# A change to a kernel

A Trainium2 kernel in raw Bass. Each change is traced through the code before it is run; then its result is given, and at the end why.

## The inputs

From the reference program:

~~~python
kernel_name = 'mk_decoder_postln_d1_seqx_r8_d62d4e'
~~~

The reference program's inputs, by name, type and shape:

~~~text
x: float32 [64, 128, 128]
ctx_768: float32 [64, 77, 96]
L0_attn_attention_mask: float32 [4, 128]
L0_attn_rel_embeddings: float32 [64, 128]
L0_attn_Wq: float32 [128, 128]
L0_attn_bq: float32 [128]
L0_attn_Wk: float32 [128, 128]
L0_attn_bk: float32 [128]
L0_attn_Wv: float32 [128, 128]
L0_attn_bv: float32 [128]
L0_attn_Wo: float32 [128, 128]
L0_attn_bo: float32 [128]
L0_attn_ln_scale: float32 [128]
L0_attn_ln_bias: float32 [128]
L0_xattn_W_d2v: float32 [128, 96]
L0_xattn_b_d2v: float32 [128]
L0_xattn_W_img: float32 [128, 128]
L0_xattn_b_img: float32 [128]
L0_xattn_W_txt: float32 [128, 128]
L0_xattn_b_txt: float32 [128]
L0_xattn_W_att0: float32 [64, 128]
L0_xattn_b_att0: float32 [64]
L0_xattn_W_att1: float32 [64, 128]
L0_xattn_b_att1: float32 [64]
L0_xattn_W_f1: float32 [512, 256]
L0_xattn_b_f1: float32 [512]
L0_xattn_W_f2: float32 [128, 512]
L0_xattn_b_f2: float32 [128]
L0_ffn_Wg: float32 [4, 128, 4]
L0_ffn_bg: float32 [4, 4]
L0_ffn_W1: float32 [4, 128, 512]
L0_ffn_b1: float32 [4, 512]
L0_ffn_W2: float32 [4, 512, 128]
L0_ffn_b2: float32 [4, 128]
~~~

## The kernel

This version passes the check below. Parts that the changes do not touch are left out, as marked.

~~~python
import math
from contextlib import ExitStack
import numpy as np
import concourse.bass as bass
from concourse import mybir
F32 = mybir.dt.float32
F16 = mybir.dt.float16
BF16 = mybir.dt.bfloat16
ALU = mybir.AluOpType
ACT = mybir.ActivationFunctionType
AX_X = mybir.AxisListType.X
AX_XY = mybir.AxisListType.XY
RMAX = bass.bass_isa.ReduceOp.max
P = 128
B, S, H = 64, 128, 128
NB = 4
NBLK = B // NB
TOK = NB * S
NH = 16
DH = H // NH
SPAN = 32
MAX_REL = 64
ATT_SCALE = -1.0 / math.sqrt(3.0 * DH)
HG = 4
UNITS = NB * NH // HG
UPB = NH // HG
NG = NH // HG
K3 = 3 * HG * DH
WIN = 2 * S - 1
ROWX = 2 * NG * 2 * NB
RPC = TOK // ROWX
CHUNKS = S // RPC
TILES = 4 * NG
# ... lines 34 to 43 stand in the diff
def by_dve(c):
    return sum(1 for k, f in DVE_CHUNKS if k <= c)
def row_x(kind, g, j, b):
    return ((kind * NG + g) * 2 + j) * NB + b
class Count:
    def __init__(self, sem, per, credit=0):
        self.sem, self.per, self.credit = sem, per, credit
    def at(self, i, n):
        return i * self.per + (n + self.credit)
def position_buckets():
    mid = SPAN // 2
    r = np.arange(-(S - 1), S)
    def bucket(rel):
        size = np.where(np.abs(rel) < mid, mid - 1, np.abs(rel)).astype(np.float64)
        log = np.ceil(np.round(np.log(size / mid) / math.log((MAX_REL - 1) / mid) * (mid - 1), 5)) + mid
        return np.where(size <= mid, size, log * np.sign(rel)).astype(int)
    c2p = np.clip(bucket(r) + SPAN, 0, 2 * SPAN - 1)
    p2c = np.clip(-bucket(-r) + SPAN, 0, 2 * SPAN - 1)
    return c2p, p2c
def runs(column):
    out, at = [], 0
# ... lines 65 to 69 left out
        at = end
    return out
def hold(eng, spare, sem, value):
    eng.wait_ge(sem, value)
    eng.sem_inc(spare, 1)
# ... lines 75 to 83 left out
def attention_stage(nc, held, dr, X):
    with ExitStack() as ctx:
        def sb(name, shape, dt=F32):
            return ctx.enter_context(nc.sbuf_tensor("a_" + name, shape, dt))
        def bank(name, dt=F32):
            return ctx.enter_context(nc.psum_tensor("a_" + name, [P, 512], dt))
        def sem(name):
            return held.enter_context(nc.semaphore("a_" + name))
        Wq, Wk, Wv, Wo = (sb(n, [P, H]) for n in ("Wq", "Wk", "Wv", "Wo"))
        bq, bk = sb("bq", [P, 1]), sb("bk", [P, 1])
        bkS = sb("bkS", [K3, NG])
        bv_all, bo_all, scale_all, bias_all = (sb(n, [P, H]) for n in ("bv_all", "bo_all", "scale_all", "bias_all"))
        ident = sb("ident", [P, P])
        half = sb("half", [P, NB])
        window = sb("window", [P, WIN], F16)
        table = sb("table", [P, NG, 2, 2, P], F16)
        low_rows = sb("low_rows", [P, 1])
        group_mask = sb("group_mask", [P, HG])
        XB = sb("XB", [P, NB, H])
        xT = sb("xT", [P, S, NB])
        QH, QL, KH, KL = (sb(n, [P, TOK], F16) for n in ("QH", "QL", "KH", "KL"))
        QN, KN = (sb(n, [P, NG, S, NB], F16) for n in ("QN", "KN"))
        QS = sb("QS", [P, NG, NB, S], F16)
        KD = sb("KD", [P, NG, HG, NB, S], F16)
        HM = sb("HM", [P, 2, TOK], F16)
# ... lines 109 to 115 stand in the diff
        ET = sb("ET", [P, 3, HG, S])
        rs = sb("rs", [P, 2, NH])
        On = sb("On", [P, 2, H])
        OT = sb("OT", [P, 2, S])
        XO, XL, R = (sb(n, [P, NB, H]) for n in ("XO", "XL", "R"))
        st = sb("st", [P, NB, 6])
        mv = sb("mv", [P, NB, 2])
        rstd = sb("rstd", [P, NB])
        flat = POS[:, :, :, :].rearrange("p f x r -> p (f x r)")
        rel, relT, pos = flat[0:2 * SPAN, 0:H], flat[:, 128:192], flat[:, 192:256]
        WkS = flat[:, 256:640].rearrange("p (g n) -> p g n", g=NG)
        PK = flat[0:K3, 640:896].rearrange("p (g n) -> p g n", g=NG)
        D = flat[0:K3, 896:1152].rearrange("p (g k n) -> p g k n", g=NG, k=2)
        c32 = flat[0:K3, 1152:1160].rearrange("p (k g) -> p k g", k=2)
        rows3 = flat[:, 1160:1172].rearrange("p (a g) -> p a g", a=3)
        col4 = flat[:, 1172:1300].rearrange("p (a n) -> p a n", a=4)
        onecol = flat[:, 1300:1332]
        term = flat[:, 1332:1335]
        flat16 = AB[:, :, :, :, :, :].rearrange("p s k g j b -> p (s k g j b)")
# ... lines 135 to 140 left out
        bG = [bank("G0"), bank("G1")]
        bS = [bank("S0"), bank("S1")]
        bE = [bank("E0"), bank("E1")]
        bO = bank("O")
        bM = bank("M")
        loaded, consts = sem("loaded"), sem("consts")
        tab_ps, tab, built = sem("tab_ps"), sem("tab"), sem("built")
        xb, xT_ps, xT_ok, v_ps, vn_ok, v_ok, kd_ok = (
            Count(sem(n), 1) for n in ("xb", "xT_ps", "xT_ok", "v_ps", "vn_ok", "v_ok", "kd_ok"))
        qk_ps, hi_ok, lo_ok = (Count(sem(n), 2) for n in ("qk_ps", "hi_ok", "lo_ok"))
        qn_in, kn_in = Count(sem("qn_in"), 16 * 3 * NG), Count(sem("kn_in"), 16 * 3 * NG)
        a_ps, hm_ok = Count(sem("a_ps"), TILES), Count(sem("hm_ok"), TILES)
        ab_ok = Count(sem("ab_ok"), TILES, credit=2)
        g_ps = Count(sem("g_ps"), CHUNKS)
        ga_ok = Count(sem("ga_ok"), len(ACT_CHUNKS))
        gd_ok = Count(sem("gd_ok"), len(DVE_CHUNKS))
        s_ps = Count(sem("s_ps"), UNITS)
        t_ok = Count(sem("t_ok"), UNITS, credit=2)
        p_ok = Count(sem("p_ok"), len(EARLY_MAX))
        e_ok = Count(sem("e_ok"), UNITS, credit=3)
# ... lines 161 to 166 stand in the diff
        ot_ok = Count(sem("ot_ok"), NB)
        w_ps = Count(sem("w_ps"), NB, credit=2)
        x_ok = Count(sem("x_ok"), 2)
        r_ok = Count(sem("r_ok"), 1, credit=1)
        link_s = Count(sem("link"), 7, credit=1)
        var_ok = Count(sem("var_ok"), 2)
        rstd_ok = Count(sem("rstd_ok"), 2)
        spare_pool, spare_dve, spare_sp = sem("spare_pool"), sem("spare_dve"), sem("spare_sp")
        block = ctx.enter_context(nc.Block())
        c2p_col, p2c_col = position_buckets()
        loads = [(dr["rel"], rel), (dr["Wk"], Wk[:, :]), (dr["bk"].rearrange("(p a) -> p a", a=1), bk[:, :])]
        loads += [(dr["bk"].rearrange("(g p) -> p g", g=NG), bkS[32 * a:32 * a + 32, :]) for a in range(3)]
        loads += [(dr["bq"].rearrange("(p a) -> p a", a=1), bq[:, :]), (dr["Wq"], Wq[:, :]), (dr["Wv"], Wv[:, :]),
                  (dr["bv"].rearrange("(a n) -> a n", a=1).to_broadcast([P, H]), bv_all[:, :])]
        late = [(dr["x"].rearrange("b s h -> s b h"), X[:, 0:B, :]), (dr["Wo"], Wo[:, :]),
                (dr["bo"].rearrange("(a n) -> a n", a=1).to_broadcast([P, H]), bo_all[:, :]),
                (dr["ln_scale"].rearrange("(a n) -> a n", a=1).to_broadcast([P, H]), scale_all[:, :]),
                (dr["ln_bias"].rearrange("(a n) -> a n", a=1).to_broadcast([P, H]), bias_all[:, :])]
        EARLY, LOADS = 16 * len(loads), 16 * (len(loads) + len(late))
        @block.sync
        def _(sp):
            def stack_queries(i, nxt):
                if nxt:
                    hold(sp, spare_sp, a_ps.sem, a_ps.at(i, TILES))
# ... lines 191 to 214 left out
        def _(pool):
# ... lines 216 to 226 left out
            def spread_keys(i, nxt):
                if nxt:
                    hold(pool, spare_pool, s_ps.sem, s_ps.at(i, UNITS))
# ... lines 230 to 232 left out
                for h in range(HG):
# ... lines 234 to 236 left out
            def values_out(i, nxt):
                if nxt:
                    hold(pool, spare_pool, pv.sem, pv.at(i, UNITS))
                hold(pool, spare_pool, vn_ok.sem, vn_ok.at(i, 1 + nxt))
                pool.tensor_copy(V[:, :, :, 0:DH], VN[:, :, :, :]).then_inc(v_ok.sem, 1)
            n = 2
            def const(ins):
                nonlocal n
                n += 1
                ins.then_inc(consts, 1)
                pool.wait_ge(consts, n)
            identity(pool, ident[:, :], P, consts, 0)
            const(pool.memset(rows3, 1.0))
            const(pool.memset(col4, 0.0))
            const(pool.affine_select(out=rows3, in_=rows3, compare_op=ALU.is_ge, fill=0.0, base=0,
                                     pattern=[[-32, 3], [-DH, HG]], channel_multiplier=1))
            const(pool.affine_select(out=rows3, in_=rows3, compare_op=ALU.is_ge, fill=0.0, base=DH - 1,
                                     pattern=[[32, 3], [DH, HG]], channel_multiplier=-1))
            const(pool.affine_select(out=col4, in_=col4, compare_op=ALU.not_equal, fill=1.0, base=0,
                                     pattern=[[-32, 4], [-1, 32]], channel_multiplier=1))
            const(pool.memset(term, 0.0))
            const(pool.affine_select(out=term[:, 2:3], in_=term[:, 2:3], compare_op=ALU.not_equal, fill=1.0,
                                     base=-(K3 + 1), pattern=[[0, 1]], channel_multiplier=1))
            const(pool.memset(term[32:64, 0:1], -1.0))
            const(pool.memset(term[64:96, 1:2], -1.0))
            const(pool.memset(low_rows[:, :], 0.0))
            const(pool.memset(low_rows[32:64, :], 1.0))
            const(pool.memset(low_rows[96:128, :], 1.0))
            const(pool.memset(PS, 0.0))
# ... lines 266 to 271 stand in the diff
            pool.wait_ge(loaded, LOADS)
            copy_block(0, 0)
            pool.wait_ge(built, BUILT)
            spread_keys(0, 0)
            values_out(0, 0)
            def power(i, n):
                pool.wait_ge(var_ok.sem, var_ok.at(i, n + 1))
                pool.tensor_tensor(rstd[:, :], rstd[:, :], half[:, :], ALU.pow).then_inc(rstd_ok.sem, 1)
            def take_max(i, u):
                hold(pool, spare_pool, t_ok.sem, t_ok.at(i, u + 1))
                pool.tensor_tensor(T[:, u % 3, :, :], T[:, u % 3, :, :],
                                   nm[:, u % 3, :].rearrange("p (h a) -> p h a", a=1).to_broadcast([P, HG, S]),
                                   ALU.subtract).then_inc(p_ok.sem, 1)
            def body(i, first=False, last=False):
                if not last:
                    copy_block(i, 1)
                if not first:
                    power(i - 1, 0)
                for u in range(UNITS):
# ... lines 291 to 305 left out
        def _(pe):
            def transposes(i, nxt):
# ... lines 308 to 310 left out
                for b in range(NB):
                    last = pe.transpose(bM[:, b * S:(b + 1) * S], XB[:, b, :], ident[:, :])
                last.then_inc(xT_ps.sem, 1)
            def project_qk(i, nxt):
                pe.wait_ge(xT_ok.sem, xT_ok.at(i, 1 + nxt))
                pe.matmul(bG[0][:, :], Wq[:, :], xT[:, ::-1, :], start=True, stop=True).then_inc(qk_ps.sem, 1)
                pe.matmul(bG[1][:, :], Wk[:, :], xT[:, :, :], start=True, stop=True).then_inc(qk_ps.sem, 1)
            def project_v(i, nxt):
                for b in range(NB):
                    last = pe.matmul(bM[:, b * S:(b + 1) * S], xT[:, :, b], Wv[:, :], start=True, stop=True)
                last.then_inc(v_ps.sem, 1)
            def bucket_tile(i, nxt, n):
                kind, g, j = n // (2 * NG), n // 2 % NG, n % 2
                if n < 2:
                    pe.wait_ge(lo_ok.sem, lo_ok.at(i, 2 * nxt + n + 1))
                else:
                    pe.wait_ge(ab_ok.sem, ab_ok.at(i, TILES * nxt + n - 1))
                if n == 0:
                    pe.wait_ge(qn_in.sem, qn_in.at(i, qn_in.per * (1 + nxt)))
                if n == 2 * NG:
                    pe.wait_ge(kn_in.sem, kn_in.at(i, kn_in.per * (1 + nxt)))
                pe.matmul(bG[n % 2][:, :], table[:, g, kind, j, :], (QN, KN)[kind][:, g, :, :],
                          start=True, stop=True).then_inc(a_ps.sem, 1)
            def position_chunk(i, nxt, c):
# ... lines 335 to 340 stand in the diff
                    pe.wait_ge(ga_ok.sem, ga_ok.at(i, ga_ok.per * nxt + by_act(c - 2)))
                    pe.wait_ge(gd_ok.sem, gd_ok.at(i, gd_ok.per * nxt + by_dve(c - 2)))
                for r in range(RPC):
                    at = c * RPC + r
                    for f in range(2):
                        last = pe.matmul(banks[f][:, r * ROWX:(r + 1) * ROWX], window[64 * f:64 * f + 64, at:at + S],
                                         AB[64 * f:64 * f + 64, at, :, :, :, :], start=True, stop=True)
                last.then_inc(g_ps.sem, 1)
            def scores(i, u):
                b, g = u // UPB, u % UPB
                pe.wait_ge(t_ok.sem, t_ok.at(i, u - 1))
                dst = bS[u % 2]
                pe.matmul(dst[:, :], QS[0:K3, g, b, :], KD[0:K3, g, :, b, :], start=True, stop=False,
                          skip_group_check=True)
                for h in range(HG):
                    last = pe.matmul(dst[:, h * S:(h + 1) * S], POS[:, h // 2, row_x(0, g, h % 2, b), :], ident[:, :],
                                     start=False, stop=h == HG - 1, is_transpose=True, skip_group_check=True)
# ... lines 358 to 378 stand in the diff
                if b == 0 and not last:
                    pe.wait_ge(vn_ok.sem, vn_ok.at(i, 2))
                if b == 0 and last:
                    pe.wait_ge(r_ok.sem, r_ok.at(i, 0))
                pe.transpose(bM[:, b * S:(b + 1) * S], On[:, b % 2, :], ident[:, :]).then_inc(ot_ps.sem, 1)
            def out_project(i, b):
                pe.wait_ge(ot_ok.sem, ot_ok.at(i, b + 1))
                pe.matmul(bM[:, b * H:(b + 1) * H], OT[:, b % 2, :], Wo[:, :], start=True, stop=True)\
                    .then_inc(w_ps.sem, 1)
            pe.wait_ge(consts, CONSTS)
# ... lines 389 to 394 stand in the diff
            transposes(0, 0)
            pe.wait_ge(tab, 2)
            pe.matmul(bO[:, 64:64 + 2 * SPAN], Wk[:, :], relT, start=True, stop=True)
            for g in range(NG):
                last = pe.matmul(bE[0][0:K3, g * 64:(g + 1) * 64], WkS[:, g, :], relT, start=True, stop=True)
            last.then_inc(tab_ps, 1)
            pe.wait_ge(tab, 5)
            project_qk(0, 0)
            project_v(0, 0)
            pe.wait_ge(tab, TAB)
            for n in range(2 * NG):
                kind, g = n // NG, n % NG
                last = pe.matmul((bS + bE)[n // 2][:, n % 2 * 256:n % 2 * 256 + 256], PS[:, kind, g, :],
                                 table[0:K3, g, kind, :, :], start=True, stop=True)
            last.then_inc(tab_ps, 1)
            pe.wait_ge(built, BUILT)
            for n in range(TILES):
                bucket_tile(0, 0, n)
            for c in range(CHUNKS):
                position_chunk(0, 0, c)
            def body(i, last=False):
                pe.wait_ge(ga_ok.sem, ga_ok.at(i, ga_ok.per))
                pe.wait_ge(gd_ok.sem, gd_ok.at(i, gd_ok.per))
                pe.wait_ge(kd_ok.sem, kd_ok.at(i, 1))
                for u in range(UNITS + TAIL):
                    if u < UNITS:
                        scores(i, u)
                    if 0 <= u - 2 < UNITS:
                        exp_transposes(i, u - 2)
                    if 0 <= u - 4 < UNITS:
                        weighted_values(i, u - 4)
                    if u == 0 and not last:
                        transposes(i, 1)
                    if u == 1 and not last:
                        project_qk(i, 1)
                    if u == 2 and not last:
                        project_v(i, 1)
# ... lines 432 to 441 stand in the diff
            body(0)
            with pe.Fori(1, NBLK - 1) as i:
                body(i)
            body(NBLK - 1, last=True)
        def spread_rows(banks, c, f):
            return (POS[:, f, :, c * RPC:(c + 1) * RPC],
                    banks[c % 2][f][:, :].rearrange("p (r x) -> p x r", x=ROWX))
        @block.scalar
        def _(act):
            def x_columns(i, nxt):
                act.wait_ge(xT_ps.sem, xT_ps.at(i, 1 + nxt))
                act.activation(xT[:, :, :].rearrange("p s b -> p b s"), bM[:, :].rearrange("p (b s) -> p b s", b=NB),
                               ACT.Copy).then_inc(xT_ok.sem, 1)
            def high_half(i, nxt, n):
                act.wait_ge(qk_ps.sem, qk_ps.at(i, 2 * nxt + n + 1))
                if nxt:
                    done = (qn_in, kn_in)[n]
                    act.wait_ge(done.sem, done.at(i, done.per))
                act.activation((QH, KH)[n][:, :], bG[n][:, :], ACT.Identity, bias=(bq, bk)[n][:, :])\
                    .then_inc(hi_ok.sem, 1)
            def high_rows(i, nxt, n):
                act.wait_ge(a_ps.sem, a_ps.at(i, TILES * nxt + n + 1))
                act.wait_ge(ab_ok.sem, ab_ok.at(i, TILES * nxt + n - 1))
                act.activation(HM[:, n % 2, :], bG[n % 2][:, :], ACT.Copy, scale=low_rows[:, :]).then_inc(hm_ok.sem, 1)
            def evacuate(i, nxt, c):
                if (c, 0) in ACT_CHUNKS or (c, 1) in ACT_CHUNKS:
                    act.wait_ge(g_ps.sem, g_ps.at(i, CHUNKS * nxt + c + 1))
                for f in range(2):
                    if (c, f) in ACT_CHUNKS:
                        dst, src = spread_rows((bG, bS), c, f)
                        act.activation(dst, src, ACT.Copy).then_inc(ga_ok.sem, 1)
            def exp_columns(i, w):
                act.wait_ge(et_ps.sem, et_ps.at(i, w + 1))
                act.wait_ge(pv.sem, pv.at(i, w - 2))
                act.activation(ET[:, w % 3, :, :], bE[w % 2][:, :], ACT.Copy).then_inc(et_ok.sem, 1)
            def exponentials(i, u):
                if u in EARLY_MAX:
                    act.wait_ge(p_ok.sem, p_ok.at(i, EARLY_MAX.index(u) + 1))
                else:
                    act.wait_ge(t_ok.sem, t_ok.at(i, u + 1))
                act.wait_ge(et_ps.sem, et_ps.at(i, u - 2))
                if u in EARLY_MAX:
                    act.activation(E[:, u % 3, :, :], T[:, u % 3, :, :], ACT.Exp, scale=-1.0).then_inc(e_ok.sem, 1)
                    return
                for h in range(HG):
# ... lines 487 to 492 stand in the diff
                act.activation(OT[:, b % 2, ::-1], bM[:, b * S:(b + 1) * S], ACT.Copy).then_inc(ot_ok.sem, 1)
            act.wait_ge(consts, CONSTS)
# ... lines 495 to 500 stand in the diff
                high_half(0, 0, n)
            for n in range(TILES):
                high_rows(0, 0, n)
            for c in range(CHUNKS):
                evacuate(0, 0, c)
            def body(i, last=False):
                for u in range(UNITS + TAIL):
                    if u == 0 and not last:
                        x_columns(i, 1)
                    if u == 1 and not last:
                        high_half(i, 1, 0)
                        high_half(i, 1, 1)
                    if 0 <= u - 3 < UNITS:
                        exp_columns(i, u - 3)
# ... lines 515 to 524 stand in the diff
                        for c in (2 * (u - UNITS), 2 * (u - UNITS) + 1):
                            evacuate(i, 1, c)
            body(0)
            with act.Fori(1, NBLK - 1) as i:
                body(i)
            body(NBLK - 1, last=True)
        @block.vector
        def _(dve):
            def low_half(i, nxt, n):
                dve.wait_ge(hi_ok.sem, hi_ok.at(i, 2 * nxt + n + 1))
                if nxt:
                    done = (qn_in, kn_in)[n]
                    dve.wait_ge(done.sem, done.at(i, done.per))
                dve.scalar_tensor_tensor((QL, KL)[n][:, :], bG[n][:, :], (bq, bk)[n][:, :], (QH, KH)[n][:, :],
                                         ALU.add, ALU.subtract).then_inc(lo_ok.sem, 1)
            def values_in(i, nxt):
                dve.wait_ge(v_ps.sem, v_ps.at(i, 1 + nxt))
                if nxt:
                    dve.wait_ge(v_ok.sem, v_ok.at(i, 1))
# ... lines 544 to 547 left out
            def split_rows(i, nxt, n):
                kind, g, j = n // (2 * NG), n // 2 % NG, n % 2
                dve.wait_ge(hm_ok.sem, hm_ok.at(i, TILES * nxt + n + 1))
                if n == 0 and nxt:
                    dve.wait_ge(g_ps.sem, g_ps.at(i, CHUNKS))
                dve.tensor_tensor(AB[:, :, kind, g, j, :], bG[n % 2][:, :].rearrange("p (s b) -> p s b", b=NB),
                                  HM[:, n % 2, :].rearrange("p (s b) -> p s b", b=NB), ALU.subtract)\
                    .then_inc(ab_ok.sem, 1)
            def evacuate(i, nxt, c):
                for f in range(2):
                    if (c, f) in DVE_CHUNKS:
                        dve.wait_ge(g_ps.sem, g_ps.at(i, CHUNKS * nxt + c + 1))
                        dst, src = spread_rows((bG, bS), c, f)
                        dve.tensor_copy(dst, src).then_inc(gd_ok.sem, 1)
            def add_positions(i, u):
                b, g = u // UPB, u % UPB
                hold(dve, spare_dve, s_ps.sem, s_ps.at(i, u + 1))
                hold(dve, spare_dve, e_ok.sem, e_ok.at(i, u - 2))
                for h in range(HG):
                    last = dve.tensor_tensor_reduce(out=T[:, u % 3, h, :], in0=bS[u % 2][:, h * S:(h + 1) * S],
                                                    in1=POS[:, h // 2, row_x(1, g, h % 2, b), :], scale=1.0,
                                                    scalar=3.0e38, op0=ALU.add, op1=ALU.min,
# ... lines 570 to 577 stand in the diff
                dve.tensor_tensor(On[:, b % 2, :].rearrange("p (h d) -> p h d", h=NH), o[:, :, 0:DH],
                                  rs[:, b % 2, :].rearrange("p (h a) -> p h a", a=1).to_broadcast([P, NH, DH]),
                                  ALU.mult).then_inc(on_ok.sem, 1)
            def sums(i, k):
                if k:
                    dve.wait_ge(link_s.sem, link_s.at(i, 4))
                else:
                    dve.wait_ge(r_ok.sem, r_ok.at(i, 1))
                for b in range(NB):
                    last = dve.bn_stats(st[:, b, :], R[:, b, :])
                last.then_inc(link_s.sem, 1)
            def variances(i, k):
                n = 4 * k
                hold(dve, spare_dve, link_s.sem, link_s.at(i, n + 1))
                for b in range(NB):
                    last = dve.bn_aggr(mv[:, b, :], st[:, b, :])
                last.then_inc(link_s.sem, 1)
                dve.wait_ge(link_s.sem, link_s.at(i, n + 2))
                dve.tensor_scalar(rstd[:, :], mv[:, :, 1], (1e-7, 1e-5)[k], None, ALU.add).then_inc(var_ok.sem, 1)
# ... lines 597 to 637 left out
            dve.sem_inc(t_ok.sem, t_ok.credit)
            dve.sem_inc(ab_ok.sem, ab_ok.credit)
            dve.sem_inc(on_ok.sem, on_ok.credit)
            dve.sem_inc(r_ok.sem, r_ok.credit)
            dve.sem_inc(link_s.sem, link_s.credit)
            dve.wait_ge(consts, CONSTS)
# ... lines 644 to 648 left out
            step(dve.tensor_copy(relT, bO[:, 0:2 * SPAN]))
            dve.wait_ge(tab_ps, 2)
            dve.tensor_scalar(pos, bO[:, 64:64 + 2 * SPAN], bk[:, :], None, ALU.add)
            for g in range(NG):
                last = dve.tensor_scalar(PK[:, g, :], bE[0][0:K3, g * 64:(g + 1) * 64], bkS[:, g:g + 1], None, ALU.add)
# ... lines 654 to 688 left out
            assert n == TAB
# ... lines 690 to 697 left out
            for m in range(4):
                last = dve.tensor_scalar(bh[K3:P, m, :], (bS + bE)[m][K3:P, :], term[K3:P, 2:3], None, ALU.mult)
            last.then_inc(built, 1)
            dve.wait_ge(built, 3)
            for m in range(4):
                kind, g = m // 2, m % 2 * 2
                last = dve.tensor_tensor(table[K3:P, g:g + 2, kind, :, :].rearrange("p g j n -> p g (j n)"),
                                         (bS + bE)[m][K3:P, :].rearrange("p (g n) -> p g n", g=2),
                                         bh[K3:P, m, :].rearrange("p (g n) -> p g n", g=2), ALU.subtract)
            last.then_inc(built, 1)
            for k in range(2):
                low_half(0, 0, k)
            values_in(0, 0)
            dve.wait_ge(built, BUILT)
            for k in range(TILES):
                split_rows(0, 0, k)
            for c in range(CHUNKS):
                evacuate(0, 0, c)
            def body(i, first=False, last=False):
# ... lines 717 to 724 stand in the diff
                    if u == 2 and not last:
                        values_in(i, 1)
                    if u in NORM_STEPS and not first:
                        norm_step(i - 1, NORM_STEPS.index(u))
                    for k in range(2 * (u - 6), 2 * (u - 6) + 2):
                        if 0 <= k < TILES and not last:
                            split_rows(i, 1, k)
                    if u >= UNITS and not last:
                        for c in (2 * (u - UNITS), 2 * (u - UNITS) + 1):
                            evacuate(i, 1, c)
                    if u == UNITS + TAIL - 1:
                        output_sum(i)
            body(0, first=True)
            with dve.Fori(1, NBLK - 1) as i:
                body(i)
            body(NBLK - 1, last=True)
            for k in range(len(NORM_STEPS)):
                norm_step(NBLK - 1, k)
# ... lines 743 to 757 left out
OC = FFN // P
EMB_SCALE = 1.0 / math.sqrt(H)
QUANT = ("d2v", "img", "txt", "att0", "att1", "f1", "f2")
def cross_attention_stage(nc, held, dr, X, CUR, SH):
    used = []
    with ExitStack() as ctx:
        def sb(name, shape, dt=F32):
            return ctx.enter_context(nc.sbuf_tensor("b_" + name, shape, dt))
        def bank(name, dt=F32):
            return ctx.enter_context(nc.psum_tensor("b_" + name, [P, 2048 // mybir.dt.size(dt)], dt))
        def sem(name):
            used.append(ctx.enter_context(nc.semaphore("b_" + name)))
            return used[-1]
# ... lines 771 to 797 left out
        ident = sb("ident", [P, P])
# ... lines 799 to 809 left out
        FU = sb("FU", [P, 4, NB, S])
        T = sb("T", [P, 4, NB, CTX])
        A = sb("A", [P, 4, NB, CTX])
        AT = sb("AT", [P, 4, NB, S])
# ... lines 814 to 816 left out
        QF = IMG[:, :, :].rearrange("p b d -> p (b d)").bitcast(BF16)[:, 0:B * S].rearrange("p (b s) -> p b s", b=B)
# ... lines 818 to 844 left out
        with nc.Block() as block:
# ... lines 846 to 854 left out
            def _(pool):
                identity(pool, ident[:, :], P, consts, 0)
# ... lines 857 to 859 left out
                pool.tensor_copy(identb[:, :], ident[:, :]).then_inc(consts, 1)
# ... lines 861 to 905 left out
            def _(act):
                for t, (name, c, k) in enumerate(tiles):
# ... lines 908 to 911 left out
                    if m < P:
                        act.activation(QT[name][0:n, 0, m:2 * m], src, ACT.Copy)
                    act.activation(dst, src, ACT.Copy).then_inc(w_cp, 1)
        def amax(block, q, src, w=None, more=()):
# ... lines 916 to 921 left out
            def _(dve):
# ... lines 923 to 933 left out
                dve.sem_inc(red, 1)
# ... lines 935 to 939 left out
        def linear_pass(tag, q, src, src_rows, width, transposed, weight, dst):
            r_ok, q_ok, t_ps, t_ok, m_ps, m_ok = (sem(tag + n) for n in ("r_ok", "q_ok", "t_ps", "t_ok", "m_ps", "m_ok"))
            cols = NB * width
            with nc.Block() as block:
# ... lines 944 to 989 left out
                def _(act):
                    jw = QUANT.index(weight)
                    def columns(n):
# ... lines 993 to 995 left out
                        act.activation(qT[0:width, n % 4, 0:CB4].rearrange("p (b c) -> p b c", b=NB),
                                       bk[n % 4][0:width, 0:NB * PITCH // 2].bitcast(BF16)
                                       .rearrange("p (b c) -> p b c", b=NB)[:, :, 0:CTX],
                                       ACT.Copy).then_inc(t_ok, 1)
# ... lines 1000 to 1088 left out
        r_ok, q_ok, t_ps, t_ok, f_ps, f_ok = (Count(sem("t_" + n), 4) for n in
                                              ("r_ok", "q_ok", "t_ps", "t_ok", "f_ps", "f_ok"))
        kk, s_ps, mx_ok, su_ok, e_ok, sm_ok, ri_ok, a_ok, at_ps, at_ok, v_ps, u_ok = (
            Count(sem("t_" + n), 8) for n in ("kk", "s_ps", "mx_ok", "su_ok", "e_ok", "sm_ok", "ri_ok", "a_ok",
                                              "at_ps", "at_ok", "v_ps", "u_ok"))
        with nc.Block() as block:
# ... lines 1095 to 1148 left out
            def _(pe):
# ... lines 1150 to 1152 left out
                with pe.Fori(0, NBLK // 4) as i:
                    for j in range(4):
                        pe.wait_ge(q_ok.sem, q_ok.at(i, j + 1))
                        for b in range(NB):
                            last = pe.transpose(bk[j][:, b * S // 2:(b + 1) * S // 2].bitcast(BF16),
                                                qb[:, j, b * S:(b + 1) * S], identb[:, :])
# ... lines 1159 to 1163 left out
                    for l in range(2):
# ... lines 1165 to 1176 left out
                        for j in range(4):
# ... lines 1178 to 1183 left out
                            for b in range(NB):
                                last = pe.transpose(bk[4 + j][0:CTX, b * S:(b + 1) * S], T[:, j, b, :], ident[:, :])
                            last.then_inc(at_ps.sem, 1)
                        for j in range(4):
# ... lines 1188 to 1190 left out
                            for b in range(NB):
                                last = pe.matmul(bk[j][:, b * S:(b + 1) * S],
# ... lines 1193 to 1195 left out
            def _(act):
                with act.Fori(0, NBLK // 4) as i:
                    for j in range(4):
                        act.wait_ge(t_ps.sem, t_ps.at(i, j + 1))
                        act.activation(qT[:, j, :], bk[j][:, 0:TOK // 2].bitcast(BF16), ACT.Copy).then_inc(t_ok.sem, 1)
# ... lines 1201 to 1204 left out
                    for l in range(2):
# ... lines 1206 to 1209 left out
                        for j in range(4):
                            n = 4 * l + j + 1
                            act.wait_ge(at_ps.sem, at_ps.at(i, n))
                            act.activation(AT[0:CTX, j, :, :].rearrange("p b s -> p (b s)"), bk[4 + j][0:CTX, :],
                                           ACT.Copy).then_inc(at_ok.sem, 1)
# ... lines 1215 to 1227 left out
        def hidden(pe, blk, oc, dst):
            at = slice(blk * NB, (blk + 1) * NB) if isinstance(blk, int) else bass.ds(blk * NB, NB)
            pe.matmul(dst, QT["f1"][:, 0, oc * P:(oc + 1) * P], QF[:, at, :], start=True, stop=False)
            return pe.matmul(dst, QT["f1"][:, 1, oc * P:(oc + 1) * P],
                             qavg[:, at].rearrange("p (b a) -> p b a", a=1)
                             .to_broadcast([P, NB, S]), start=False, stop=True)
# ... lines 1234 to 1298 left out
        h_ps, hr_ok, q_ok = (Count(sem("y_" + n), 2 * OC, credit=c) for n, c in
                             (("h_ps", 0), ("hr_ok", OC), ("q_ok", 0)))
        y_ps, st_ok, mv_ok, var_ok, rstd_ok, nb_ok, n_ok, xf_ok = (
            Count(sem("y_" + n), 2) for n in ("y_ps", "st_ok", "mv_ok", "var_ok", "rstd_ok", "nb_ok", "n_ok", "xf_ok"))
        t_ps, t_ok, xw_ok, s_ok = (Count(sem("y_" + n), 2, credit=2) for n in ("t_ps", "t_ok", "xw_ok", "s_ok"))
# ... lines 1304 to 1307 left out
        with nc.Block() as block:
# ... lines 1309 to 1323 left out
            def _(pe):
# ... lines 1325 to 1329 left out
                pe.sem_inc(t_ps.sem, t_ps.credit)
                hidden_chunks(0, 0)
                with pe.Fori(0, NBLK // 2) as i:
                    for j in range(2):
                        pe.wait_ge(q_ok.sem, q_ok.at(i, (j + 1) * OC))
                        for t in range(NB):
                            for oc in range(OC):
                                last = pe.matmul(bk[4 + j][:, t * H:(t + 1) * H], QH[:, j, oc, t * S:(t + 1) * S],
# ... lines 1338 to 1340 left out
                    for j in range(2):
                        pe.wait_ge(t_ok.sem, t_ok.at(i, j - 1))
                        pe.wait_ge(n_ok.sem, n_ok.at(i, j + 1))
                        for t in range(NB):
                            last = pe.transpose(bk[6 + j][:, t * S:(t + 1) * S], R[:, j, t, :], ident[:, :])
                        last.then_inc(t_ps.sem, 1)
            @block.scalar
            def _(act):
# ... lines 1349 to 1354 left out
                act.sem_inc(t_ok.sem, t_ok.credit)
                act.sem_inc(hr_ok.sem, hr_ok.credit)
                act.wait_ge(folded, 2)
                relus(0, 0)
                with act.Fori(0, NBLK // 2) as i:
# ... lines 1360 to 1366 left out
                    for j in range(2):
                        act.wait_ge(t_ps.sem, t_ps.at(i, j + 1))
                        act.activation(CUR[:, bass.ds((i * 2 + j) * TOK, TOK)], bk[6 + j][:, :], ACT.Copy)\
                            .then_inc(t_ok.sem, 1)
            @block.vector
            def _(dve):
                dve.tensor_tensor(hscale[:, :], sc[:, 5:6], qi[:, 5:6], ALU.mult).then_inc(folded, 1)
                dve.tensor_scalar(hbias[:, :], bf1[:, :], qi[:, 5:6], None, ALU.mult).then_inc(folded, 1)
                dve.sem_inc(s_ok.sem, s_ok.credit)
                dve.sem_inc(xw_ok.sem, xw_ok.credit)
# ... lines 1377 to 1411 left out
def experts_stage(nc, held, dr, CUR, SH):
    with ExitStack() as ctx:
        def sb(name, shape, dt=F32):
            return ctx.enter_context(nc.sbuf_tensor("c_" + name, shape, dt))
        def bank(name, dt=F32):
            return ctx.enter_context(nc.psum_tensor("c_" + name, [P, 2048 // mybir.dt.size(dt)], dt))
        def sem(name):
            return held.enter_context(nc.semaphore("c_" + name))
# ... lines 1420 to 1427 left out
        ident = sb("ident", [P, P])
# ... lines 1429 to 1445 left out
        bG = bank("G")
# ... lines 1447 to 1453 left out
        with nc.Block() as block:
# ... lines 1455 to 1460 left out
            def _(pool):
                identity(pool, ident[:, :], P, consts, 0)
# ... lines 1463 to 1469 left out
            def _(dve):
# ... lines 1471 to 1474 left out
                for stage in range(3):
                    for full, hi, lo, dims in parts:
# ... lines 1477 to 1480 left out
                        elif stage == 1:
                            ins = dve.tensor_copy(h, f)
                        else:
                            ins = dve.tensor_tensor(l, f, h, ALU.subtract)
# ... lines 1485 to 1490 left out
        def pairs(name, credit=0):
            return Count(sem(name), 2, credit)
        def groups(name, credit=0):
            return Count(sem(name), GROUPS, credit)
        def chunks(name, credit=0):
            return Count(sem(name), GROUPS * OC, credit)
        ch_ok, cl_ok, g_ps, d_ok, ex_ok, cw_ok, ct_ps, ct_ok = (
            pairs(n) for n in ("ch_ok", "cl_ok", "g_ps", "d_ok", "ex_ok", "cw_ok", "ct_ps", "ct_ok"))
        rows_in, b_in = Count(sem("rows_in"), 32), Count(sem("b_in"), 2 * 16 * EXPERTS)
        y_ps, p_ok, y_ok = groups("y_ps", credit=1), groups("p_ok", credit=2), groups("y_ok", credit=GROUPS)
        h_ps, hf_ok, hh_ok, hl_ok = (chunks(n, c) for n, c in (("h_ps", 0), ("hf_ok", 0), ("hh_ok", 4), ("hl_ok", 4)))
        route = Count(sem("route"), 2 * 10)
# ... lines 1503 to 1529 left out
        def gate(pe, n, m):
# ... lines 1531 to 1533 left out
            for t in range(NB):
                dst, tok = bG[:, t * EXPERTS:(t + 1) * EXPERTS], slice(t * P, (t + 1) * P)
# ... lines 1536 to 1539 left out
        def gate_rows(pe, n, m):
            pe.wait_ge(cw_ok.sem, cw_ok.at(n, m + 1))
            pe.transpose(bG[0:NB * EXPERTS, 0:P], CWN[:, :, :].rearrange("p t e -> p (t e)"), ident[:, :])\
                .then_inc(ct_ps.sem, 1)
        with nc.Block() as block:
            @block.tensor
            def _(pe):
                pe.sem_inc(y_ps.sem, y_ps.credit)
# ... lines 1548 to 1561 left out
            def high_half(act, n, m):
# ... lines 1563 to 1565 left out
                act.activation(Ch[:, m % 2, :], CUR[:, tokens(n, m)], ACT.Copy).then_inc(ch_ok.sem, 1)
# ... lines 1567 to 1576 left out
            def gate_rows_copy(act, n, m):
# ... lines 1578 to 1580 left out
                act.activation(CWR[:, m % 2, :], bG[0:NB * EXPERTS, 0:P], ACT.Copy, scale=1.0 / WSCALE)\
                    .then_inc(ct_ok.sem, 1)
            @block.scalar
            def _(act):
                act.sem_inc(hh_ok.sem, hh_ok.credit)
# ... lines 1586 to 1627 left out
            def _(dve):
                dve.sem_inc(hl_ok.sem, hl_ok.credit)
                dve.sem_inc(p_ok.sem, p_ok.credit)
                dve.sem_inc(y_ok.sem, y_ok.credit)
                def col(t):
                    return t.rearrange("p (t a) -> p t a", a=1).to_broadcast([P, NB, EXPERTS])
                def routing(n, m, part):
# ... lines 1635 to 1642 left out
                    if part == 0:
                        dve.wait_ge(g_ps.sem, g_ps.at(n, m + 1))
                        link(dve.scalar_tensor_tensor(
                            LG[:, :, :], bG[:, 0:NB * EXPERTS].rearrange("p (t e) -> p t e", t=NB), 1.0 / WSCALE,
# ... lines 1647 to 1702 left out
def output_stage(nc, held, X, CUR, out):
    with ExitStack() as ctx:
        def sb(name, shape, dt=F32):
            return ctx.enter_context(nc.sbuf_tensor("d_" + name, shape, dt))
        def sem(name):
            return held.enter_context(nc.semaphore("d_" + name))
        ident = sb("ident", [P, P])
        half = sb("half", [P, NB])
        CB = sb("CB", [P, DEPTH, TOK])
        O = sb("O", [P, DEPTH, NB, H])
# ... lines 1713 to 1717 left out
        cb_ok, t_ps, st_ok, mv_ok, var_ok, rstd_ok, nb_ok, n_ok = (
            Count(sem(n), DEPTH, c) for n, c in (("cb_ok", 0), ("t_ps", DEPTH), ("st_ok", 0), ("mv_ok", 0),
                                                 ("var_ok", 0), ("rstd_ok", 0), ("nb_ok", 0), ("n_ok", DEPTH)))
        stored = [Count(sem(f"stored{j}"), 16, 16) for j in range(DEPTH)]
        out_rows = out.rearrange("b s h -> s b h")
        with nc.Block() as block:
            @block.gpsimd
            def _(pool):
                identity(pool, ident[:, :], P, consts, 0)
# ... lines 1727 to 1744 left out
            def _(pe):
                pe.wait_ge(consts, 3)
                pe.sem_inc(t_ps.sem, t_ps.credit)
                with pe.Fori(0, NBLK // DEPTH) as i:
                    for j in range(DEPTH):
                        pe.wait_ge(n_ok.sem, n_ok.at(i, j + 1 - DEPTH))
                        pe.matmul(bT[j][:, :], ident[:, :], X[:, bass.ds((i * DEPTH + j) * NB, NB), :],
                                  start=True, stop=False, skip_group_check=True)
                        pe.wait_ge(cb_ok.sem, cb_ok.at(i, j + 1))
                        for t in range(NB):
                            last = pe.matmul(bT[j][:, t * S:(t + 1) * S], CB[:, j, t * S:(t + 1) * S], ident[:, :],
# ... lines 1756 to 1758 left out
            def _(dve):
                def sums(i, j):
                    dve.wait_ge(t_ps.sem, t_ps.at(i, j + 1))
                    for t in range(NB):
                        last = dve.bn_stats(st[:, j, t, :], bT[j][:, t * S:(t + 1) * S])
# ... lines 1764 to 1774 left out
                dve.sem_inc(n_ok.sem, n_ok.credit)
# ... lines 1776 to 1782 left out
            def _(act):
                with act.Fori(0, NBLK // DEPTH) as i:
                    for j in range(DEPTH):
                        act.wait_ge(nb_ok.sem, nb_ok.at(i, j + 1))
                        act.wait_ge(stored[j].sem, stored[j].at(i, 0))
                        for t in range(NB):
                            last = act.activation(O[:, j, t, :], bT[j][:, t * S:(t + 1) * S], ACT.Identity,
# ... lines 1790 to 1792 left out
            def _(sp):
                for j in range(DEPTH):
                    sp.sem_inc(stored[j].sem, stored[j].credit)
                with sp.Fori(0, NBLK // DEPTH) as i:
                    for j in range(DEPTH):
                        sp.wait_ge(n_ok.sem, n_ok.at(i, j + 1))
                        sp.dma_start(out_rows[:, bass.ds((i * DEPTH + j) * NB, NB), :], O[:, j, :, :])\
# ... lines 1800 to 1802 left out
def build(nc, a, out):
# ... lines 1804 to 1807 left out
    with ExitStack() as ctx:
        X = ctx.enter_context(nc.sbuf_tensor("X", [P, B, H], F32))
        attention_stage(nc, ctx, dr, X)
        CUR = ctx.enter_context(nc.sbuf_tensor("CUR", [P, B * S], F32))
# ... lines 1812 to 1815 left out
def kernel(**inputs):
# ... lines 1817 to 1827 left out
    out = nc.dram_tensor("out", (B, S, H), _mybir.dt.float32, kind="ExternalOutput").ap()
# ... lines 1829 to 1831 left out
~~~

## The check

Each version is built for the chip and then run in the instruction-level simulator with its race detector on. The run must end, and the outputs must be finite and agree with the reference within bounds. A version can fail by a data race, a semaphore race, a deadlock, NaN or inf, wrong values, a read of memory that it has not written, or a refusal by the build. The simulator fills memory that was never written with NaN and refuses most reads of bytes that still belong to an earlier tile.

## Change 1, to the kernel above

~~~diff
--- before.py
+++ after.py
@@ -34,10 +34,12 @@
 TAIL = CHUNKS // 2
 NORM_STEPS = (2, 3, 4, 5, 6, 7, 9)
 C2P_MID, P2C_MID = 47, 17
-CONSTS, TAB, BUILT = 20, 10, 4
+CONSTS, TAB, BUILT = 21, 10, 4
 DVE_CHUNKS = tuple((c, 1) for c in range(1, CHUNKS))
 ACT_CHUNKS = tuple((c, f) for c in range(CHUNKS) for f in range(2) if (c, f) not in DVE_CHUNKS)
 EARLY_MAX = range(6, 14)
+VCOLS = 32
+OUT_ROWS, OUT_NORM, OUT_COLS = (14, 15, 18, 20), (15, 16, 18, 20), (16, 17, 19, 21)
 HALVES = ((0, 0), (0, 1), (1, 0))
 def by_act(c):
     return sum(1 for k, f in ACT_CHUNKS if k <= c)
@@ -109,7 +111,8 @@
         AB = sb("AB", [P, S, 2, NG, 2, NB], F16)
         POS = sb("POS", [P, 2, ROWX, S])
         VN = sb("VN", [P, NB, NH, DH])
-        V = sb("V", [P, NB, NH, DH + 1])
+        V = sb("V", [P, NB, NH, VCOLS])
+        OC = sb("OC", [P, 2, UPB, S])
         T = sb("T", [P, 3, HG, S])
         nm = sb("nm", [P, 3, HG])
         E = sb("E", [P, 3, HG, S])
@@ -161,6 +164,8 @@
         et_ps = Count(sem("et_ps"), UNITS, credit=3)
         et_ok = Count(sem("et_ok"), UNITS, credit=2)
         pv = Count(sem("pv"), UNITS, credit=3)
+        oc_ok = Count(sem("oc_ok"), NB, credit=1)
+        oc_ps = Count(sem("oc_ps"), NB, credit=2)
         rs_ok = Count(sem("rs_ok"), NB)
         on_ok = Count(sem("on_ok"), NB, credit=1)
         ot_ps = Count(sem("ot_ps"), NB, credit=2)
@@ -266,6 +271,7 @@
             const(pool.memset(table[96:128, :, :, :, :], 0.0))
             const(pool.memset(QN[96:128, :, :, :], 1.0))
             const(pool.memset(KN[96:128, :, :, :], 1.0))
+            const(pool.memset(V[:, :, :, :], 0.0))
             const(pool.memset(V[:, :, :, DH:DH + 1], 1.0))
             const(pool.memset(half[:, :], -0.5))
             assert n == CONSTS
@@ -335,6 +341,8 @@
                 banks = (bG, bS)[c % 2]
                 if c == 0:
                     pe.wait_ge(ab_ok.sem, ab_ok.at(i, TILES * (1 + nxt)))
+                if c == 0 and nxt:
+                    pe.wait_ge(on_ok.sem, on_ok.at(i, 2))
                 if c == 1 and nxt:
                     pe.wait_ge(t_ok.sem, t_ok.at(i, UNITS))
                 if c >= 2:
@@ -358,21 +366,32 @@
                 last.then_inc(s_ps.sem, 1)
             def exp_transposes(i, w):
                 pe.wait_ge(e_ok.sem, e_ok.at(i, w + 1))
-                pe.wait_ge(et_ok.sem, et_ok.at(i, w - 1))
+                if w < 2:
+                    pe.wait_ge(on_ok.sem, on_ok.at(i, 0))
+                else:
+                    pe.wait_ge(et_ok.sem, et_ok.at(i, w - 1))
                 for h in range(HG):
                     last = pe.transpose(bE[w % 2][:, h * S:(h + 1) * S], E[:, w % 3, h, :], ident[:, :])
                 last.then_inc(et_ps.sem, 1)
+            def out_rows(i, b, last):
+                pe.wait_ge(oc_ok.sem, oc_ok.at(i, b + 1))
+                if b >= 2:
+                    pe.wait_ge(et_ok.sem, et_ok.at(i, UNITS - 3 + b))
+                elif not last:
+                    pe.wait_ge(ab_ok.sem, ab_ok.at(i, 2 * TILES - 1 + b))
+                for g in range(UPB):
+                    last = pe.transpose((bG + bE)[b][:, g * S:(g + 1) * S], OC[:, b % 2, g, :], ident[:, :])
+                last.then_inc(oc_ps.sem, 1)
             def weighted_values(i, w):
                 b, g = w // UPB, w % UPB
                 pe.wait_ge(et_ok.sem, et_ok.at(i, w + 1))
                 if g == 0:
-                    pe.wait_ge(on_ok.sem, on_ok.at(i, b))
+                    pe.wait_ge(oc_ok.sem, oc_ok.at(i, b))
                     if b == 0:
                         pe.wait_ge(v_ok.sem, v_ok.at(i, 1))
                 for h in range(HG):
-                    at = (g * HG + h) * (DH + 1)
-                    last = pe.matmul(bO[:, at:at + DH + 1], ET[:, w % 3, h, :], V[:, b, g * HG + h, :],
-                                     start=True, stop=True)
+                    last = pe.matmul(bO[VCOLS * h:VCOLS * (h + 1), g * S:(g + 1) * S], V[:, b, g * HG + h, :],
+                                     ET[:, w % 3, h, :], start=True, stop=True)
                 last.then_inc(pv.sem, 1)
             def out_transpose(i, b, last):
                 pe.wait_ge(on_ok.sem, on_ok.at(i, b + 1))
@@ -389,6 +408,7 @@
             pe.wait_ge(loaded, LOADS)
             pe.sem_inc(et_ps.sem, et_ps.credit)
             pe.sem_inc(pv.sem, pv.credit)
+            pe.sem_inc(oc_ps.sem, oc_ps.credit)
             pe.sem_inc(ot_ps.sem, ot_ps.credit)
             pe.sem_inc(w_ps.sem, w_ps.credit)
             pe.transpose(bO[:, 0:2 * SPAN], rel, ident[0:2 * SPAN, 0:2 * SPAN]).then_inc(tab_ps, 1)
@@ -432,10 +452,12 @@
                     for n in range(2 * (u - 6), 2 * (u - 6) + 2):
                         if 0 <= n < TILES and not last:
                             bucket_tile(i, 1, n)
-                    if u >= 8 and (u - 8) % UPB == 0:
-                        out_transpose(i, (u - 8) // UPB, last)
-                    if u >= 9 and (u - 9) % UPB == 0:
-                        out_project(i, (u - 9) // UPB)
+                    if u in OUT_ROWS:
+                        out_rows(i, OUT_ROWS.index(u), last)
+                    if u - 1 in OUT_COLS:
+                        out_project(i, OUT_COLS.index(u - 1))
+                    if u in OUT_COLS:
+                        out_transpose(i, OUT_COLS.index(u), last)
                     if u >= UNITS and not last:
                         for c in (2 * (u - UNITS), 2 * (u - UNITS) + 1):
                             position_chunk(i, 1, c)
@@ -487,6 +509,10 @@
                     last = act.activation(E[:, u % 3, h, :], T[:, u % 3, h, :], ACT.Exp, bias=nm[:, u % 3, h:h + 1],
                                           scale=-1.0)
                 last.then_inc(e_ok.sem, 1)
+            def unit_columns(i, b):
+                act.wait_ge(pv.sem, pv.at(i, UPB * (b + 1)))
+                act.wait_ge(oc_ps.sem, oc_ps.at(i, b - 1))
+                act.activation(OC[:, b % 2, :, :].rearrange("p g s -> p (g s)"), bO[:, :], ACT.Copy).then_inc(oc_ok.sem, 1)
             def out_columns(i, b):
                 act.wait_ge(ot_ps.sem, ot_ps.at(i, b + 1))
                 act.wait_ge(w_ps.sem, w_ps.at(i, b - 1))
@@ -495,6 +521,7 @@
             act.wait_ge(loaded, LOADS)
             act.sem_inc(e_ok.sem, e_ok.credit)
             act.sem_inc(et_ok.sem, et_ok.credit)
+            act.sem_inc(oc_ok.sem, oc_ok.credit)
             x_columns(0, 0)
             act.wait_ge(tab, 5)
             for n in range(2):
@@ -515,10 +542,12 @@
                     for n in range(2 * (u - 6), 2 * (u - 6) + 2):
                         if 0 <= n < TILES and not last:
                             high_rows(i, 1, n)
+                    if u >= 7 and (u - 7) % UPB == 0 and u < 7 + UNITS:
+                        unit_columns(i, (u - 7) // UPB)
                     if u < UNITS:
                         exponentials(i, u)
-                    if u >= 8 and (u - 8) % UPB == 0:
-                        out_columns(i, (u - 8) // UPB)
+                    if u in OUT_COLS:
+                        out_columns(i, OUT_COLS.index(u))
                     if u >= UNITS and not last:
                         if u == UNITS:
                             act.wait_ge(t_ok.sem, t_ok.at(i, UNITS))
@@ -570,8 +599,8 @@
                                                     accum_out=nm[:, u % 3, h:h + 1])
                 last.then_inc(t_ok.sem, 1)
             def softmax_outputs(i, b):
-                dve.wait_ge(pv.sem, pv.at(i, UPB * (b + 1)))
-                o = bO[:, 0:NH * (DH + 1)].rearrange("p (h e) -> p h e", h=NH)
+                dve.wait_ge(oc_ps.sem, oc_ps.at(i, b + 1))
+                o = (bG + bE)[b][:, :].rearrange("p (h e) -> p h e", h=NH)
                 dve.reciprocal(rs[:, b % 2, :], o[:, :, DH]).then_inc(rs_ok.sem, 1)
                 dve.wait_ge(rs_ok.sem, rs_ok.at(i, b + 1))
                 dve.wait_ge(ot_ps.sem, ot_ps.at(i, b - 1))
@@ -717,8 +746,9 @@
                 for u in range(UNITS + TAIL):
                     if u < UNITS:
                         add_positions(i, u)
-                    if u >= 7 and (u - 7) % UPB == 0 and (u - 7) // UPB < NB:
-                        softmax_outputs(i, (u - 7) // UPB)
+                    for b in range(NB):
+                        if u == OUT_NORM[b]:
+                            softmax_outputs(i, b)
                     if u == 1 and not last:
                         low_half(i, 1, 0)
                         low_half(i, 1, 1)
~~~

### Trace

1. The diff, in order.
 - `CONSTS` goes from 20 to 21. `VCOLS = 32` and the step tables `OUT_ROWS`, `OUT_NORM`, `OUT_COLS` are new.
 - `V` widens to 32 columns per head. `OC` [P,2,4,128] is new.
 - Semaphores `oc_ok` (credit 1) and `oc_ps` (credit 2) are new.
 - Pool gains a memset of all of `V`.
 - `position_chunk` c=0 gains a wait on `on_ok`.
 - `exp_transposes` waits on `on_ok` for w<2. `out_rows` writes G0, G1, E0, E1.
 - `weighted_values` swaps its operands and writes `bO` at 32-partition strips.
 - The PE tail is rescheduled, and credits are given on PE and ACT.
 - ACT gains `unit_columns`, and `out_columns` moves.
 - DVE's `softmax_outputs` reads `(bG + bE)[b]` at new steps.

2. Constants: UNITS=16, UPB=4, NG=4, ROWX=64, RPC=8, CHUNKS=16, TILES=16, TAIL=8, so u runs 0..23. One added `const(...)` matches 20 to 21. The memset of `V` precedes the memset of column `DH` to 1.0, and `const` waits between them; `values_out` later writes only `0:DH`. Columns 9..31 stay zero, so nothing unwritten reaches the matmul.

3. Space, bytes per partition: `V` +5888 and `OC` +4096. The attention tensors with `X` (32768), `POS` (65536), `AB` and `KD` (16384 each) and the rest sum to about 204150, against about 212,800 usable. More than 8 KiB remains. The eight PSUM banks are unchanged.

4. Shapes. `pe.matmul(bO[VCOLS * h:VCOLS * (h + 1), g * S:(g + 1) * S], V[...], ET[...])` takes stationary [128 keys, 32] and moving [128 keys, 128 queries], giving [32,128]. Output starts 0/32/64/96 are legal column tiles. The Trainium skill's TensorE page ties the column tile to the output's start partition at exactly those values, and its PSUM page lets different column tiles use one bank together. Every matmul is a single start/stop, so cleared bits in a quadrant cost nothing. Four g by four h fill all of `bO` before ACT copies it. Transposing `OC[:, b%2, g, :]` puts head g*4+h, element e at column g*128+h*32+e, which is what `"p (h e) -> p h e"` with h=16 reads. Column 8 is the sum. The final multiply has one PSUM input and `rs` in SBUF.

5. Is `bO` or `OC` overwritten early? `oc_ok.at(i,b)` = 4i+b+1, credit included, so 4i+b copies are complete before block b writes `bO`. `unit_columns(b)` waits for pv 4(b+1), all of its block; PE's next write needs this very copy. `oc_ps.at(i,b-1)` = 4i+b+1 means 4i+b-1 row transposes, hence b-2 has released the `OC` slot. Both hold across i as well.

6. Are G0 and G1 free at u=14 and 15? `ab_ok.at(i, 2*TILES-1+b)` is 16i+33 for b=0. Credit 2, the first 16 and 16i leave 15 increments: splits 0..14, the last even tile, on G0. For b=1 all 16 are needed, covering tile 15 on G1. `split_rows` waits for `hm_ok`, so ACT's reads are covered too. In the last body the opening `ga_ok`/`gd_ok` waits cover the previous evacuations. Reuse: `position_chunk` c=0 waits `on_ok.at(i,2)` = 4i+3, two normalisations done, which are the G0 and G1 readers. Closed.

7. E0 and E1: `et_ok.at(i, UNITS-3+b)` gives 16i+17 for b=2, so columns 0..14 are copied; 14 is E0's last. For b=3, 16 copies cover w=15 on E1. The next block's w=0,1 wait on `on_ok.at(i,0)` = 4i+1, all four outputs of the previous block. In block 0 the credit meets it, and PE has already waited on `built`.

8. Can `bM` collide: a transpose into its later columns while ACT reads earlier ones? PE order is u=16 transpose 0; u=17 project 0, transpose 1; u=18 project 1; u=19 transpose 2; u=20 project 2; u=21 transpose 3; u=22 project 3. Each project waits `ot_ok` of its block before the next transpose goes out. The project-before-transpose order within u=17 is what prevents the collision. All finish before `output_sum` at u=23.

9. Deadlock, early and middle trips. ACT u=7 `unit_columns(0)` needs pv 4, from PE u=7, which needs exp column 3 from ACT u=6. PE u=8 needs the copy from ACT u=7. PE u=14 `out_rows(0)` needs split 14 at DVE u=13 and the ACT u=7 copy. ACT u=15 `unit_columns(2)` needs weighted 11 (PE u=15) and `out_rows(0)` (PE u=14); neither needs exponential 15, which follows. DVE u=15 adds positions 15 from PE's `scores` at u=15, then needs PE u=14.

10. Deadlock, tail. PE u=16 weighted 12 needs ACT u=15; transpose 0 needs DVE u=15; chunk 0 needs softmax 1 at DVE u=16, which needs `out_rows(1)` at PE u=15. Softmax 2 at DVE u=18 precedes that step's evacuations and needs `out_rows(2)`, issued before PE u=18's chunks, plus transpose 0. PE u=19 transpose 2 needs DVE u=18. ACT u=19 copy 3 needs weighted 15 at PE u=19, issued before its chunks. PE u=20 `out_rows(3)` needs ACT u=19; DVE u=20 follows; PE u=21 transpose 3 follows DVE u=20. No cycle appears in the last body either, where `elif not last` drops the `ab_ok` wait.

11. Semaphores: `oc_ok` is incremented only by ACT and `oc_ps` only by PE, credits included. Local `OC` shadows the later module constant harmlessly, and in `out_rows` the argument `last` is read before being reassigned. Does `On` lose a guard with `on_ok` leaving `weighted_values`? `ot_ps.at(i, b-1)` still releases its slots. Lines 291 to 305, 308 to 310 and 597 to 637 are left out, so the pool order and the release of `bM` at a block's start rest on unseen, unchanged lines.

12. Nothing printed fails. The riskiest new access is `out_rows` writing G0/G1 between the last bucket split and the next chunk; the `ab_ok` wait before it and `on_ok.at(i, 2)` after it close both sides. The remaining doubt is how the builder treats fp32 column-tiled outputs and the unseen lines. The forecast is a pass.

Verdict before the run: it passes the check (chance of passing: 87 in 100).

### Result

The version passed the check. It also gave the right result on a Trainium2 chip.

## Why change 1 passed

A near version failed with a data race:

~~~text
PsumBankConflict: PSUM bank conflict (core 0): PE WRITE(a_M) and the earlier Activation READ(a_M) both use PSUM bank 7, partitions 0-31, and nothing orders them: the earlier instruction is Activation instruction #113 and engine PE is only synchronized with Activation instructions through #112.
Prior Instruction I-2867 : ACT Activation wait:S[a_w_ps]>=1 out=[dt.float32@a_OT_set+127:[[256, 128], [-1, 128]]] in=[dt.float32@a_M_set:[[512, 128], [1, 128]], 0, 1, 0] func=ActivationFunctionType.Copy  update:S[a_ot_ok]++1
[cut]
~~~

From that version to this one:

~~~diff
--- before.py
+++ after.py
@@ -455,8 +455,8 @@
                     if u in OUT_ROWS:
                         out_rows(i, OUT_ROWS.index(u), last)
+                    if u - 1 in OUT_COLS:
+                        out_project(i, OUT_COLS.index(u - 1))
                     if u in OUT_COLS:
                         out_transpose(i, OUT_COLS.index(u), last)
-                    if u - 1 in OUT_COLS:
-                        out_project(i, OUT_COLS.index(u - 1))
                     if u >= UNITS and not last:
                         for c in (2 * (u - UNITS), 2 * (u - UNITS) + 1):
~~~

The tightest place is bank `bM`. `OUT_COLS` is `(16, 17, 19, 21)`, so only at u = 17 do both calls fire: `out_project` for b = 0 and `out_transpose` for b = 1. The transpose writes columns 128 to 255 of `bM` while ACT's `out_columns` for b = 0 may still read columns 0 to 127.

For b = 1, `out_transpose` waits only on `on_ok`, a DVE count. That DVE work waits for the row transposes (`oc_ps`) and, through `ot_ps.at(i, 0)` = 4i+2 with credit 2, only for the previous blocks' transposes; it does not wait for ACT's copy of transpose 0. Only `out_project` waits on ACT: `pe.wait_ge(ot_ok.sem, ot_ok.at(i, b + 1))`. Issued first, it makes PE wait for the copy before writing the bank again.

The near version had the two calls the other way round. Its message fits. ACT #113 reads `a_M` from column 0 and waits for `a_w_ps` >= 1, which is `w_ps.at(0, -1)` = 0 - 1 + 2, so i = 0, b = 0. PE is synchronized only through #112. The printed lines do not name the PE instruction; it is likely the b = 1 transpose.

The message shows the rule: an unordered PE write and ACT read in one bank and the same partitions conflict. The Trainium skill's PSUM page says the same, disjoint columns included.

The trace in hindsight. The forecast was right. Step 8 decided it: it listed PE's order on `bM` and named the project-before-transpose order at u = 17, which is exactly where the near version differs.

The counts agree on a recount: `oc_ok` 4i+b+1, `ab_ok` 16i+33, `et_ok` 16i+17, `on_ok` 4i+3.

Step 12 named G0/G1 as the riskiest access; the near run points at `bM` instead, which step 8 had closed. Step 11 said that it leaned on left-out lines, and step 8's claim about `output_sum` at u = 23 leans on the left-out lines 597 to 637 too.

The result settles step 12's doubt over the builder and the column-tiled fp32 outputs; the correct chip run is separate evidence.

To carry over. When a rescheduling puts a PE write and a semaphore-waiting call on the same PSUM bank into one loop step, check which call carries the wait on the other engine's read, even if the columns are disjoint.
